# A change to a kernel

A Trainium2 kernel in raw Bass. Each change is traced through the code before it is run; then its result is given, and at the end why.

## The inputs

From the reference program:

~~~python
kernel_name = 'mk_xattn_ffn_d1_seqx_r2_3bbf11'
~~~

The reference program's inputs, by name, type and shape:

~~~text
x: float32 [8, 512, 512]
ctx_1024: float32 [8, 512, 512]
mask_BxS2_bf1: bool [8, 512]
L0_xattn_Wq: float32 [512, 512]
L0_xattn_bq: float32 [512]
L0_xattn_Wk: float32 [512, 512]
L0_xattn_bk: float32 [512]
L0_xattn_Wv: float32 [512, 512]
L0_xattn_bv: float32 [512]
L0_xattn_Wo: float32 [512, 512]
L0_xattn_bo: float32 [512]
L0_ffn_Ws: float32 [512, 8]
L0_ffn_bs: float32 [8]
L0_ffn_W1: float32 [8, 512, 2048]
L0_ffn_b1: float32 [8, 2048]
L0_ffn_W2: float32 [8, 2048, 512]
L0_ffn_b2: float32 [8, 512]
~~~

## The kernel

This version passes the check below. Parts that the changes do not touch are left out, as marked.

~~~python
from contextlib import ExitStack
import concourse.bass as bass
from concourse import mybir
F32 = mybir.dt.float32
F32R = mybir.dt.float32r
BF16 = mybir.dt.bfloat16
F16 = mybir.dt.float16
I32 = mybir.dt.int32
U8 = mybir.dt.uint8
ALU = mybir.AluOpType
ACT = mybir.ActivationFunctionType
AX = mybir.AxisListType
P = 128
QUAD = 32
BANK = 512
MASKED = 2.0 ** 100
class Sem:
    def __init__(self, ctx, nc, name):
        self.sem = ctx.enter_context(nc.semaphore(name))
        self.count = 0
class Queues:
    def __init__(self):
        self.steps = {"pe": [], "act": [], "dve": [], "pool": [], "sp": []}
    def put(self, engine, waits, run, done=None, by=1):
        if done is not None:
            done.count += by
        self.steps[engine].append((list(waits), run, done, by))
        return None if done is None else (done, done.count)
    def emit(self, engine, handle):
        reached = {}
        for waits, run, done, by in self.steps[engine]:
            for sem, value in waits:
# ... lines 33 to 36 left out
            if done is not None:
                last.then_inc(done.sem, by)
def attention_moe_kernel(nc, x, ctx_in, mask, Wq, bq, Wk, bk, Wv, bv, Wo, bo,
                         Ws, bs, W1, b1, W2, b2, out, hn_rows, mask_rows):
    B, S, D = x.shape
    SK = ctx_in.shape[1]
    E = Ws.shape[1]
    F = W1.shape[2]
    DH = QUAD
    H = D // DH
    N = B * S
    K = N // E
    DC = D // P
    TB = S // P
    KT = SK // P
    NT = N // P
    HG = P // DH
    GB = H // HG
# ... lines 55 to 63 left out
    put = q.put
    with ExitStack() as top:
        def sem(name):
            return Sem(top, nc, name)
        def sb(scope, name, shape, dt=F32):
            return scope.enter_context(nc.sbuf_tensor(name, shape, dt))
        NGEN = 6
        ps_att = top.enter_context(nc.psum_tensor("ps_att", [P, BANK], F32))
        ps_den = top.enter_context(nc.psum_tensor("ps_den", [P, BANK], F32))
        ps_gen = [top.enter_context(nc.psum_tensor(f"ps_gen{i}", [P, BANK], F32)) for i in range(NGEN)]
        ident = sb(top, "ident", [P, P])
        probs = sb(top, "probs", [P, NT, E])
# ... lines 76 to 90 left out
        def take_bank():
            i = next(k for k in gen_order if k not in gen_open)
            gen_order.remove(i)
            gen_order.append(i)
            if i in gen_late:
                flush()
            waits, gen_free[i] = gen_free[i], []
            return i, waits
        s_gen = sem("s_gen")
        s_ev_act = sem("s_ev_act")
        s_ev_dve = sem("s_ev_dve")
        def raw(ap):
            return ap.bitcast(F32)
# ... lines 104 to 113 left out
        t_x1_all, t_hn_all = [], []
        with ExitStack() as p1:
# ... lines 116 to 124 left out
            xT = [sb(p1, f"xT_{k}", [P, DC, S], F32R) for k in ("hi", "lo")]
            cT = [sb(p1, f"cT_{k}", [P, DC, SK], F32R) for k in ("hi", "lo")]
# ... lines 127 to 132 left out
            NP_ = 6
            p_ring = [sb(p1, f"p_ring{i}", [P, S]) for i in range(NP_)]
            NX = 4
            x_in = [sb(p1, f"x_in{i}", [P, D]) for i in range(NX)]
            maxes = sb(p1, "maxes", [P, HG * TB])
            nmax = [sb(p1, f"nmax_{k}", [HG * TB, P], F32R) for k in ("hi", "lo")]
            rden = sb(p1, "rden", [P, S])
            att_n = sb(p1, "att_n", [P, S])
            oT = [sb(p1, f"oT_{k}", [P, GB, S], F32R) for k in ("hi", "lo")]
# ... lines 142 to 173 left out
            def store_split(bank, dst, view, bias, t_full, waits, stored, lo_waits=()):
                if bias is None:
                    t_hi = put("act", [t_full] + waits, lambda e: e.activation(dst[0], view, ACT.Copy), s_ev_act)
                else:
                    t_hi = put("act", [t_full, t_bias] + waits, lambda e: e.activation(
                        dst[0], view, ACT.Identity, bias=bias), s_ev_act)
                def lo():
                    w = [t_full, t_hi, *lo_waits] + waits
# ... lines 182 to 194 left out
            def load_tile(kind, b, t):
                engine, sems = ("sp", s_first_in) if b == 0 else ("pool", s_x_in)
# ... lines 197 to 199 left out
                tk = put(engine, x_in_free[slot], lambda e: e.dma_start(x_in[slot][:, :], src), sems[slot], 16)
# ... lines 201 to 205 left out
            def transpose_tile(kind, b, t):
# ... lines 207 to 209 left out
                def run(e):
                    for c in range(DC):
                        last = e.transpose(ps_gen[bank][:, c * P:(c + 1) * P], x_in[slot][:, c * P:(c + 1) * P], ident[:, :])
                    return last
                tf = put("pe", free + [tk, t_ident], run, s_gen)
                x_in_free[slot] = [tf]
                view = ps_gen[bank][:, :].rearrange("p (c t) -> p c t", c=DC)
# ... lines 217 to 236 left out
            def load_weight(w, src):
                def chunk(c):
                    slot = staged[0] % NP_
                    staged[0] += 1
                    t_in = put("sp", stage_free[slot], lambda e: e.dma_start(
# ... lines 242 to 246 left out
            def load_wo(c):
                slot = x_turn[0] % NX
                x_turn[0] += 1
                t_in = put("pool", x_in_free[slot], lambda e: e.dma_start(
# ... lines 251 to 283 left out
            bank, free = take_bank()
# ... lines 285 to 288 left out
            bank, free = take_bank()
# ... lines 290 to 302 left out
            def project_v(b, t):
                bank, free = take_bank()
# ... lines 305 to 319 left out
            def project_qk(w, g):
# ... lines 321 to 330 left out
                def finish(tf):
                    bank = held["bank"]
                    gen_open.discard(bank)
                    gen_order.remove(bank)
                    gen_order.append(bank)
                    (t_xT_read if w == "q" else t_cT_read)[:] = [tf]
                    n = ("q", "k").index(w) * DC + c4
                    store_split(bank, [qk[w, "hi"][:, :], qk[w, "lo"][:, :]], ps_gen[bank][:, :],
                                bias_cols[:, n:n + 1], tf, qk_free[w, "hi"], stack, qk_free[w, "lo"])
                def stack(*parts):
                    order = ("hi", "lo", "hi") if w == "q" else ("hi", "hi", "lo")
                    sems = {"hi": s_stack[k][w], "lo": s_stack_lo[k][w]}
                    for part in ("hi", "lo"):
                        for h in range(HG):
                            for r in range(3):
                                if order[r] != part:
                                    continue
                                put("pool" if w == "k" else "sp", [parts[("hi", "lo").index(part)], t_const] + stack_free[k],
                                    lambda e, h=h, r=r, part=part: e.dma_start(
                                        raw(dst[r * DH:(r + 1) * DH, h, :]), raw(qk[w, part][h * DH:(h + 1) * DH, :])), sems[part], 16)
                    t_hi_out, t_lo_out = [(sm, sm.count) for sm in sems.values()]
# ... lines 352 to 360 left out
                def part(i):
                    free = begin() if i == 0 else []
                    wh, wl = w_hi[w][:, i, cols], w_lo[w][:, i, cols]
                    mh, ml = src[0][:, i, :], src[1][:, i, :]
                    psum = ps_gen[held["bank"]][:, :]
                    def run(e):
                        e.matmul(psum, lhsT=wh, rhs=mh, start=(i == 0), stop=False)
                        e.matmul(psum, lhsT=wh, rhs=ml, start=False, stop=False)
                        return e.matmul(psum, lhsT=wl, rhs=mh, start=False, stop=(i == DC - 1))
                    tiles = t_tr["x" if w == "q" else "c", b]
                    assert len(tiles) == 2 * TB
                    waits = free + tiles + t_w[w] if i == 0 else []
                    tf = put("pe", waits, run, s_gen)
# ... lines 374 to 381 left out
            def row_max(g, h, t):
                bank, free = take_bank()
# ... lines 384 to 391 left out
            def max_rows(g):
                tf, tm = last_max[0]
                bank, free = take_bank()
                tt = put("pe", free + [tm, t_ident], lambda e: e.transpose(
                    ps_gen[bank][0:HG * TB, 0:P], maxes[:, :], ident[:, :]), s_gen)
                maxes_free[:] = [tt]
                view = ps_gen[bank][0:HG * TB, 0:P]
                t_hi = put("act", [tt] + nmax_free, lambda e: e.activation(nmax[0][:, :], view, ACT.Copy, scale=-1.0), s_ev_act)
                def lo():
# ... lines 401 to 417 left out
            def scores(g, kt, h):
                ks, qs = kst[g % NST], qst[g % NST]
                slot = sc_turn[0] % NP_
                bank, free = take_bank()
# ... lines 422 to 439 left out
            def attend(g, kt, psum):
                b, c4 = divmod(g, GB)
                slots = [p_slot[g, kt, h] for h in range(HG)]
                def run(e):
                    for h in range(HG):
                        w = v_sb[:, kt, (c4 * HG + h) * DH:(c4 * HG + h + 1) * DH] if psum is ps_att else ones[:, :]
                        last = e.matmul(psum[h * DH:(h + 1) * DH, :], lhsT=w, rhs=p_ring[slots[h][0]][:, :],
                                        start=(kt == 0), stop=(kt == KT - 1))
                    return last
# ... lines 449 to 467 left out
                def split_output():
                    tn = tr[0]
                    bias = bias_cols[:, 2 * DC + c4:2 * DC + c4 + 1]
                    free = list(oT_free)
                    th = put("act", [tn, t_bias] + free, lambda e: e.activation(
                        oT[0][:, c4, :], att_n[:, :], ACT.Identity, bias=bias), s_oh)
                    def lo():
                        tl = put("dve", [tn, th] + free, lambda e: e.scalar_tensor_tensor(
# ... lines 476 to 494 left out
            def output_sum(b, t, chunks):
# ... lines 496 to 498 left out
                bank, free = held_out[b, t]
                cols = slice(t * P, (t + 1) * P)
                def run(e):
                    for c in chunks:
                        oh, ol = oT[0][:, c, cols], oT[1][:, c, cols]
                        wh, wl = w_hi["o"][:, c, :], w_lo["o"][:, c, :]
                        e.matmul(ps_gen[bank][:, :], lhsT=oh, rhs=wh, start=(c == 0), stop=False)
                        e.matmul(ps_gen[bank][:, :], lhsT=oh, rhs=wl, start=False, stop=False)
                        last = e.matmul(ps_gen[bank][:, :], lhsT=ol, rhs=wh, start=False, stop=(c == GB - 1))
                    return last
                return put("pe", free + t_oT[b, chunks[-1]] + t_w["o"], run, s_gen)
            def output_tile(b, t, chunks=tuple(range(GB))):
# ... lines 511 to 515 left out
                bank, _ = held_out[b, t]
# ... lines 517 to 531 left out
            def route_tile(b, t):
                n = b * TB + t
                slot, th, tsh = t_hn[n]
                bank, free = take_bank()
                def run(e):
                    for c in range(DC):
                        last = e.transpose(ps_gen[bank][:, c * P:(c + 1) * P], x_in[slot][:, c * P:(c + 1) * P], ident[:, :])
                    return last
# ... lines 540 to 546 left out
            def logits_tile(b, t):
                n = b * TB + t
                bank, free = take_bank()
                own = hnT_of(n)
                def run(e):
                    for c in range(DC):
                        last = e.matmul(ps_gen[bank][c * QUAD:(c + 1) * QUAD, 0:P], lhsT=ws_sb[:, c, :], rhs=own[:, c, :],
                                        start=True, stop=True)
                    return last
                tf = put("pe", free + [held_hnT[n], t_bias_in, t_ws0], run, s_gen)
                lgT = own[:, 0, :]
                held_lg[n] = put("act", [tf], lambda e: e.activation(
                    lgT, ps_gen[bank][:, 0:P], ACT.Copy), s_ev_act)
                gen_free[bank] = [held_lg[n]]
            def logits_back(b, t):
                n = b * TB + t
                bank, free = take_bank()
                tf = put("pe", free + [held_lg[n]], lambda e: e.transpose(ps_gen[bank][:, 0:P], hnT_of(n)[:, 0, :], ident[:, :]), s_gen)
                hnT_free[:] = [tf]
                parts = ps_gen[bank][:, 0:P].rearrange("p (c w) -> p w c", w=QUAD)[:, 0:E, :]
                ts = put("dve", [tf], lambda e: e.reduce_sum(probs[:, n, :], parts, AX.X), s_ev_dve)
                gen_free[bank] = [ts]
                tl = put("dve", [ts], lambda e: e.tensor_tensor(probs[:, n, :], probs[:, n, :], bs_b[:, :], ALU.add), s_lg)
                if t == TB - 1:
                    softmax_rows(b, tl)
            def softmax_rows(b, t):
                v = probs[:, b * TB:(b + 1) * TB, :]
                def wide(a):
                    return a[:, :].rearrange("p (t a) -> p t a", a=1).to_broadcast([P, TB, E])
                t = put("dve", [t], lambda e: e.reduce_max(rt_max[:, :], v, AX.X), s_lg)
                t = put("dve", [t], lambda e: e.tensor_tensor(v, v, wide(rt_max), ALU.subtract), s_lg)
                t = put("act", [t], lambda e: e.activation(v, v, ACT.Exp), s_hnT)
                t = put("dve", [t], lambda e: e.reduce_sum(rt_sum[:, :], v, AX.X), s_lg)
                t = put("dve", [t], lambda e: e.reciprocal(rt_sum[:, :], rt_sum[:, :]), s_lg)
                t = put("dve", [t], lambda e: e.tensor_tensor(v, v, wide(rt_sum), ALU.mult), s_lg)
                rows = hn_rows[b * S:(b + 1) * S, D:D + E].rearrange("(t p) e -> p t e", p=P)
                put("sp", [t], lambda e: e.dma_start(rows, v), s_probs_store, 16)
# ... lines 584 to 586 left out
            def place(a, b, steps):
                for k, step in enumerate(steps):
                    places.append((a + (b - a) * (k + 0.5) / len(steps), step))
# ... lines 590 to 607 left out
            for b in range(B - 1):
                at = (b + 1) * GB + 0.5
                for step, shift in ((load_residual, -0.24), (add_bias, -0.12), (output_tile, 0.0), (route_tile, 0.15),
                                    (logits_tile, 0.21), (logits_back, 0.27)):
                    place(at + shift, at + shift + 0.52, each(step, b))
            place(0.0, 0.3, [lambda c=c: load_wo(c) for c in range(DC)])
            place(0.4, 0.85, [lambda c=c: wo_steps[c]() for c in range(DC)])
            places.sort(key=lambda p: p[0])
            for step in project_qk("k", 0) + project_qk("q", 0) + project_qk("k", 1) + project_qk("q", 1) :
                step()
# ... lines 618 to 625 left out
            def fill(time):
# ... lines 627 to 629 left out
                while places and places[0][0] < time:
                    places.pop(0)[1]()
            for i in range(NG):
                for kt in range(KT):
# ... lines 634 to 637 left out
                    fill(time[0])
                    if before[0] >= 0:
                        attend(*before, ps_att)
                    fill(time[1])
                    if before[0] >= 0:
                        attend(*before, ps_den)
                    scores(i, kt, 2)
                    fill(time[2])
                    scores(i, kt, 3)
                    fill(time[3])
                    fill(time[4])
# ... lines 649 to 652 left out
            for t in range(TB):
                add_bias(B - 1, t)
            attend(NG - 1, KT - 1, ps_att)
            attend(NG - 1, KT - 1, ps_den)
            for t in range(TB):
                output_sum(B - 1, t, tuple(range(GB - 1)))
            while soon:
                soon.pop(0)()
            flush()
            for t in range(TB):
                output_tile(B - 1, t, (GB - 1,))
                if t > 0:
                    route_tile(B - 1, t - 1)
                flush()
            route_tile(B - 1, TB - 1)
            for f in (logits_tile, logits_back):
                for t in range(TB):
                    f(B - 1, t)
            t_probs = (s_lg, s_lg.count)
            t_x1_all = [(s_x1_store, s_x1_store.count)]
# ... lines 673 to 842 stand in the diff
            t_in, t_sp = {}, {}
            def load_piece(n):
                ex, j = pieces[n]
                r = n % NR
                w1v = W1[ex, :, j * FB:(j + 1) * FB].rearrange("(c p) f -> p c f", p=P)
                w2v = W2[ex, j * FB:(j + 1) * FB, :].rearrange("(c p) d -> p c d", p=P)
# ... lines 849 to 871 stand in the diff
            def transpose_rows(ex, tt):
                slot = (ex % 2) * TT + tt
                k = tt % 2
                psum = ps_tr[k]
                def run(e):
                    for c in range(DC):
                        last = e.transpose(psum[:, c * P:(c + 1) * P], rows[slot][:, c * P:(c + 1) * P], ident[:, :])
                    return last
                tf = put("pe", tr_free[k] + [t_rows[ex, tt]] + t_part2, run, s_gen)
                view = psum[:, :].rearrange("p (c t) -> p c t", c=DC)
                dst = [d[:, :, tt * P:(tt + 1) * P] for d in hT[ex % 2]]
                th = put("act", [tf] + hT_free[ex % 2], lambda e: e.activation(dst[0], view, ACT.Copy), s_ev_act)
                tl = put("dve", [tf, th] + hT_free[ex % 2], lambda e: e.tensor_tensor(dst[1], view, raw(dst[0]), ALU.subtract), s_ev_dve)
                tr_free[k] = [th, tl]
                t_hT[ex] = [th, tl]
            s_gfree = [[], []]
            t_gel = {}
            def up(ex, j):
                n = ex * NPIECE + j // 2
                w = w1s[n % NS]
                col = slice((j % 2) * P, (j % 2 + 1) * P)
                k = j % 2
                hh = hT[ex % 2]
                tf = put("pe", up_free[k] + [t_sp[n][0]] + t_hT[ex], lambda e: three(
                    ps_up[k][:, :], [((w[0][:, c, col], w[1][:, c, col]), (hh[0][:, c, :], hh[1][:, c, :])) for c in range(DC)], e), s_up)
                if j % 2:
                    split_free[n % NS][0] = [tf]
                if j == NF - 1:
                    hT_free[ex % 2] = [tf]
                bias = b1_cols[:, ex * NF + j:ex * NF + j + 1]
                tg = put("act", [tf, t_b1] + s_gfree[k], lambda e: e.activation(
                    gel[k][:, :], ps_up[k][:, :], ACT.Gelu_apprx_tanh, bias=bias), s_gelu)
                th = put("act", [tf, t_b1] + s_gfree[k], lambda e: e.activation(
                    gel_s[k][0][:, :], ps_up[k][:, :], ACT.Gelu_apprx_tanh, bias=bias), s_gelu)
                up_free[k] = [th]
                tl = put("dve", [th], lambda e: e.tensor_tensor(
                    gel_s[k][1][:, :], gel[k][:, :], raw(gel_s[k][0][:, :]), ALU.subtract), s_gel_lo)
                t_gel[ex, j] = [th, tl]
            def down(ex, j):
# ... lines 911 to 918 stand in the diff
                        e.matmul(ps_y[tt], lhsT=gh, rhs=wh, start=(j == 0), stop=False)
# ... lines 920 to 931 stand in the diff
            t_b2 = {}
            def load_b2(ex):
                k = ex % 2
                t_b2[ex] = put("sp", b2_free[k] + t_part2 + t_part1, lambda e: e.dma_start(
                    b2_b[k][:, :], b2[ex:ex + 1, :].to_broadcast([P, D])), s_b2[k], 16)
            t_added = [list(t_x1_all)]
            def finish(ex, tf):
                k = ex % 2
                before = t_added[0]
# ... lines 941 to 947 stand in the diff
                        y_out[tt][:, :], y_sb[tt][:, :], ACT.Copy, scale=rows[slot][:, D + ex:D + ex + 1]), s_y)
                    y_sb_free[tt] = [to]
                    rows_free[slot] = [to]
                    ta = put("pool", [to] + before, lambda e, tt=tt: e.indirect_dma_start(
                        out_tok, bass.IndirectOffsetOnAxis(ap=idx[:, ex, tt:tt + 1], axis=0),
                        y_out[tt][:, :], None, compute_op=ALU.add), s_add[tt], 16)
                    y_out_free[tt] = [ta]
# ... lines 955 to 970 stand in the diff
            up(0, 0)
            for i, (ex, j) in enumerate(order):
# ... lines 973 to 978 stand in the diff
                        load_piece(n + NR)
                    if n + 2 < len(pieces):
# ... lines 981 to 991 stand in the diff
            def _(e):
                q.emit("sp", e)
            @block.gpsimd
            def _(e):
                q.emit("pool", e)
            @block.scalar
            def _(e):
                q.emit("act", e)
            @block.vector
            def _(e):
                q.emit("dve", e)
            @block.tensor
            def _(e):
                q.emit("pe", e)
_INS = ['x', 'ctx_1024', 'mask_BxS2_bf1', 'L0_xattn_Wq', 'L0_xattn_bq', 'L0_xattn_Wk', 'L0_xattn_bk', 'L0_xattn_Wv',
        'L0_xattn_bv', 'L0_xattn_Wo', 'L0_xattn_bo', 'L0_ffn_Ws', 'L0_ffn_bs', 'L0_ffn_W1', 'L0_ffn_b1', 'L0_ffn_W2',
        'L0_ffn_b2']
def kernel(**inputs):
    import numpy as np
    import concourse.bacc as bacc
# ... lines 1012 to 1014 left out
    for name in _INS:
        a = np.ascontiguousarray(inputs[name])
        arrays[f"in_{name}"] = a
        args.append(nc.dram_tensor(f"in_{name}", a.shape, mybir.dt.from_np(a.dtype), kind="ExternalInput").ap())
# ... lines 1019 to 1026 left out
~~~

## The check

Each version is built for the chip and then run in the instruction-level simulator with its race detector on. The run must end, and the outputs must be finite and agree with the reference within bounds. A version can fail by a data race, a semaphore race, a deadlock, NaN or inf, wrong values, a read of memory that it has not written, or a refusal by the build. The simulator fills memory that was never written with NaN and refuses most reads of bytes that still belong to an earlier tile.

## Change 1, to the kernel above

~~~diff
--- before.py
+++ after.py
@@ -673,170 +673,23 @@
             t_hn_all = [(s, s.count) for s in (s_hn_store, s_probs_store)]
             t_part1 = [(s, s.count) for s in (s_gen, s_st, s_av, s_ev_act, s_ev_dve, s_exp, s_oh, s_ol, s_nrm, s_rd,
                                               s_norm, s_hnT, s_lg, s_x1)] + t_x1_all + t_hn_all
-        gate_stack = top
-        idx = sb(gate_stack, "idx", [P, E, K // P], I32)
-        HALF = E // 2
-        A_N, B_N = QUAD, K // QUAD
-        with ExitStack() as p2:
-            s_go = sem("s_go")
-            pT = sb(p2, "pT", [P, 2 * P])
-            expert_of = sb(p2, "expert_of", [P, E])
-            same = sb(p2, "same", [P, P], BF16)
-            tri = sb(p2, "tri", [P, P], BF16)
-            ones_h = sb(p2, "ones_h", [P, P], BF16)
-            ones_f = sb(p2, "ones_f", [P, P])
-            junk = sb(p2, "junk", [P, 2 * P], BF16)
-            cnt = sb(p2, "cnt", [P, 1], F32)
-            cnt_h = sb(p2, "cnt_h", [P, 1], BF16)
-            thr = sb(p2, "thr", [P, 1], I32)
-            cand = sb(p2, "cand", [P, 1], I32)
-            okc = sb(p2, "okc", [P, 1])
-            thr_d = sb(p2, "thr_d", [P, E])
-            thr_b = sb(p2, "thr_b", [P, E])
-            marks = sb(p2, "marks", [P, 2, NT, E], BF16)
-            tot = [sb(p2, f"tot{i}", [P, 2, NT, E]) for i in range(2)]
-            first = sb(p2, "first", [P, 2, NT, E])
-            slot_f = sb(p2, "slot_f", [P, NT, E])
-            slot_e = sb(p2, "slot_e", [P, NT, E])
-            slot_i = sb(p2, "slot_i", [P, NT, E], I32)
-            sa = sb(p2, "sa", [P, NT, E], I32)
-            sbb = sb(p2, "sbb", [P, NT, E], I32)
-            sa_h = sb(p2, "sa_h", [P, NT, E], F16)
-            sb_h = sb(p2, "sb_h", [P, NT, E], F16)
-            iota = sb(p2, "iota", [P, QUAD], F16)
-            tok = sb(p2, "tok", [P, NT], F16)
-            hot_a = sb(p2, "hot_a", [P, NT * E, A_N], F16)
-            hot_b = sb(p2, "hot_b", [P, NT * E, B_N], F16)
-            s_c2, s_sel, s_cnt, s_tot2 = sem("s_c2"), sem("s_sel"), sem("s_cnt"), sem("s_tot2")
-            def dve(waits, run):
-                return put("dve", waits, run, s_sel)
-            TOK0 = N // 2
-            put("pool", t_part1, lambda e: e.iota(iota[:, :], pattern=[[1, QUAD]], base=0, channel_multiplier=0,
-                                                  allow_small_or_imprecise_dtypes=True), s_c2)
-            put("pool", [(s_c2, s_c2.count)], lambda e: e.iota(tok[:, :], pattern=[[P, NT]], base=-TOK0, channel_multiplier=1,
-                                             allow_small_or_imprecise_dtypes=True), s_c2)
-            put("pool", [(s_c2, s_c2.count)], lambda e: e.memset(ones_h[:, :], 1.0), s_c2)
-            put("pool", [(s_c2, s_c2.count)], lambda e: e.memset(ones_f[:, :], 1.0), s_c2)
-            t = (s_c2, s_c2.count)
-            put("pool", [t], lambda e: e.affine_select(out=tri[:, :], in_=ones_h[:, :], compare_op=ALU.is_ge, fill=0.0,
-                                                       base=0, pattern=[[1, P]], channel_multiplier=-1), s_c2)
-            t_c2 = (s_c2, s_c2.count)
-            t = dve(t_part1, lambda e: e.reduce_max(expert_of[:, :], ident[:, :].rearrange("p (t e) -> p e t", e=E), AX.X))
-            t_same = dve([t], lambda e: e.tensor_copy(
-                same[:, :].rearrange("p (t e) -> p t e", e=E),
-                expert_of[:, :].rearrange("p (a e) -> p a e", a=1).to_broadcast([P, P // E, E])))
-            t_thr0 = dve([], lambda e: e.memset(thr[:, :], 0))
-            bank, free = take_bank()
-            def run(e):
-                for r in range(2):
-                    last = e.transpose(ps_gen[bank][:, r * P:(r + 1) * P],
-                                       probs[:, r * 16:(r + 1) * 16, :].rearrange("p t e -> p (t e)"), ident[:, :])
-                return last
-            t = put("pe", free + t_part1, run, s_gen)
-            t_pT = dve([t], lambda e: e.tensor_copy(pT[:, :], ps_gen[bank][:, 0:2 * P]))
-            t_thr = t_thr0
-            for bit in range(29, -1, -1):
-                t = dve([t_thr], lambda e, bit=bit: e.tensor_single_scalar(cand[:, :], thr[:, :], 1 << bit, ALU.bitwise_or))
-                t = dve([t, t_pT], lambda e: e.tensor_scalar(
-                    junk[:, :], pT[:, :], cand[:, 0:1].bitcast(F32), 0.0, ALU.is_ge, ALU.add, accum_out=cnt[:, :]))
-                t = dve([t], lambda e: e.tensor_copy(cnt_h[:, :], cnt[:, :]))
-                t = put("pe", [t, t_same], lambda e: e.matmul(ps_den[:, 0:1], lhsT=same[:, :], rhs=cnt_h[:, :], start=True, stop=True), s_cnt)
-                t = dve([t], lambda e: e.scalar_tensor_tensor(
-                    okc[:, :], ps_den[:, 0:1], float(K), cand[:, :].bitcast(F32), ALU.is_ge, ALU.mult))
-                t_thr = dve([t], lambda e: e.tensor_tensor(thr[:, :].bitcast(F32), thr[:, :].bitcast(F32), okc[:, :], ALU.max))
-            t = dve([t_thr], lambda e: e.tensor_scalar(thr_d[:, :], ident[:, 0:E], thr[:, 0:1].bitcast(F32), None, ALU.mult))
-            t = put("pe", [t, t_c2], lambda e: e.matmul(ps_den[:, 0:E], lhsT=ones_f[:, :], rhs=thr_d[:, :], start=True, stop=True), s_cnt)
-            t = dve([t], lambda e: e.tensor_copy(thr_b[:, :], ps_den[:, 0:E]))
-            wide_thr = thr_b[:, :].rearrange("p (a e) -> p a e", a=1).to_broadcast([P, NT, E])
-            dve([t], lambda e: e.tensor_tensor(marks[:, 0, :, :], probs[:, :, :], wide_thr, ALU.is_gt))
-            t_marks = dve([], lambda e: e.tensor_tensor(marks[:, 1, :, :], probs[:, :, :], wide_thr, ALU.is_equal))
-            flat = marks[:, :, :, :].rearrange("p m t e -> p (m t e)")
-            t_in = put("pe", [t_marks, t_c2], lambda e: e.matmul(ps_att[:, :], lhsT=tri[:, :], rhs=flat, start=True, stop=True), s_tot2)
-            t_tt = put("pe", [], lambda e: e.matmul(ps_den[:, :], lhsT=ones_h[:, :], rhs=flat, start=True, stop=True), s_tot2)
-            merged = "p m t e -> p (m t e)"
-            t = dve([t_tt], lambda e: e.tensor_copy(tot[0][:, :, :, :].rearrange(merged), ps_den[:, :]))
-            t_first = dve([t], lambda e: e.tensor_copy(first[:, :, :, :], tot[0][:, :, :, :]))
-            t = t_first
-            step, cur = 1, 0
-            while step < NT:
-                a, b_ = tot[cur], tot[1 - cur]
-                dve([t], lambda e, a=a, b_=b_, s=step: e.tensor_copy(b_[:, :, 0:s, :], a[:, :, 0:s, :]))
-                t = dve([], lambda e, a=a, b_=b_, s=step: e.tensor_tensor(
-                    b_[:, :, s:NT, :], a[:, :, s:NT, :], a[:, :, 0:NT - s, :], ALU.add))
-                step, cur = 2 * step, 1 - cur
-            run_tot, rank = tot[cur], tot[1 - cur]
-            t = dve([t], lambda e: e.tensor_tensor(first[:, :, :, :], run_tot[:, :, :, :], first[:, :, :, :], ALU.subtract))
-            t = dve([t, t_in], lambda e: e.tensor_tensor(rank[:, :, :, :].rearrange(merged), ps_att[:, :], first[:, :, :, :].rearrange(merged), ALU.add))
-            above = run_tot[:, 0, NT - 1:NT, :].to_broadcast([P, NT, E])
-            t = dve([t], lambda e: e.tensor_tensor(slot_e[:, :, :], rank[:, 1, :, :], above, ALU.add))
-            t = dve([t], lambda e: e.tensor_tensor(slot_e[:, :, :], slot_e[:, :, :], marks[:, 1, :, :], ALU.mult))
-            t = dve([t], lambda e: e.tensor_tensor(slot_f[:, :, :], rank[:, 0, :, :], marks[:, 0, :, :], ALU.mult))
-            t = dve([t], lambda e: e.tensor_tensor(slot_f[:, :, :], slot_f[:, :, :], slot_e[:, :, :], ALU.add))
-            t = dve([t], lambda e: e.tensor_scalar(slot_i[:, :, :], slot_f[:, :, :], -1.0, None, ALU.add))
-            dve([t], lambda e: e.tensor_single_scalar(sa[:, :, :], slot_i[:, :, :], A_N - 1, ALU.bitwise_and))
-            t = dve([], lambda e: e.tensor_single_scalar(sbb[:, :, :], slot_i[:, :, :], 5, ALU.arith_shift_right))
-            dve([t], lambda e: e.tensor_copy(sa_h[:, :, :], sa[:, :, :]))
-            t = dve([], lambda e: e.tensor_copy(sb_h[:, :, :], sbb[:, :, :]))
-            def spread(a, n):
-                return a[:, :, :].rearrange("p t e -> p (t e)").rearrange("p (c a) -> p c a", a=1).to_broadcast([P, NT * E, n])
-            def count(n):
-                return iota[:, 0:n].rearrange("p (a n) -> p a n", a=1).to_broadcast([P, NT * E, n])
-            t_b = dve([t, t_c2], lambda e: e.tensor_tensor(hot_b[:, :, :], spread(sb_h, B_N), count(B_N), ALU.is_equal))
-            view = hot_b[:, :, :].rearrange("p (t e) b -> p t (e b)", e=E)
-            t_b = dve([t_b], lambda e: e.tensor_tensor(
-                view, view, tok[:, :].rearrange("p (t a) -> p t a", a=1).to_broadcast([P, NT, E * B_N]), ALU.mult))
-            t_a = dve([], lambda e: e.tensor_tensor(hot_a[:, :, :], spread(sa_h, A_N), count(A_N), ALU.is_equal))
-            t_idx = None
-            for hf in range(2):
-                psum = ps_gen[hf]
-                def run(e, hf=hf, psum=psum):
-                    for n in range(NT):
-                        c = slice(n * E + hf * HALF, n * E + (hf + 1) * HALF)
-                        last = e.matmul(psum[:, 0:HALF * B_N], lhsT=hot_a[:, c, :].rearrange("p e a -> p (e a)"),
-                                        rhs=hot_b[:, c, :].rearrange("p e b -> p (e b)"), start=(n == 0), stop=(n == NT - 1))
-                    return last
-                t = put("pe", [t_a, t_b, t_pT], run, s_cnt)
-                for e4 in range(HALF):
-                    for r in range(P // QUAD):
-                        srcv = psum[e4 * QUAD:(e4 + 1) * QUAD, e4 * B_N + r:(e4 + 1) * B_N:P // QUAD]
-                        t_idx = dve([t], lambda e, srcv=srcv, r=r, k=hf * HALF + e4: e.tensor_scalar(
-                            idx[r * QUAD:(r + 1) * QUAD, k, :], srcv, float(TOK0), None, ALU.add))
         FB = 2 * P
         NPIECE = F // FB
         NF = F // P
         TT = K // P
         with ExitStack() as p3:
             NR, NS = 3, 3
+            idx = sb(p3, "idx", [P, E, TT], I32)
             w1_raw = [sb(p3, f"w1_raw{i}", [P, DC, FB]) for i in range(NR)]
             w2_raw = [sb(p3, f"w2_raw{i}", [P, 2, D]) for i in range(NR)]
             w1s = [[sb(p3, f"w1_{k}{i}", [P, DC, FB], F32R) for k in ("hi", "lo")] for i in range(NS)]
             w2s = [[sb(p3, f"w2_{k}{i}", [P, 2, D], F32R) for k in ("hi", "lo")] for i in range(NS)]
             rows = [sb(p3, f"rows{i}", [P, ROW]) for i in range(2 * TT)]
-            hT = [[sb(p3, f"hT_{k}{i}", [P, DC, K], F32R) for k in ("hi", "lo")] for i in range(2)]
-            gel = [sb(p3, f"gel{i}", [P, K]) for i in range(2)]
-            gel_s = [[sb(p3, f"gel_{k}{i}", [P, K], F32R) for k in ("hi", "lo")] for i in range(2)]
-            b2_b = [sb(p3, f"b2_b{i}", [P, D]) for i in range(2)]
-            y_sb = [sb(p3, f"y_sb{i}", [P, D]) for i in range(TT)]
-            y_out = [sb(p3, f"y_out{i}", [P, D]) for i in range(TT)]
             b1_raw = sb(p3, "b1_raw", [P, P])
             b1_cols = sb(p3, "b1_cols", [P, P])
-            t_part2 = [t_idx, (s_cnt, s_cnt.count), (s_tot2, s_tot2.count), t_c2]
             s_w1_in = [sem(f"s_w1_in{i}") for i in range(NR)]
             s_w2_in = [sem(f"s_w2_in{i}") for i in range(NR)]
-            s_b1, s_b2 = sem("s_b1"), [sem(f"s_b2{i}") for i in range(2)]
-            s_split = sem("s_split")
-            s_rows = [sem(f"s_rows{i}") for i in range(2 * TT)]
-            s_up, s_gelu, s_gel_lo, s_down = sem("s_up"), sem("s_gelu"), sem("s_gel_lo"), sem("s_down")
-            s_yb, s_y, s_add = sem("s_yb"), sem("s_y"), [sem(f"s_add{i}") for i in range(TT)]
-            ps_up = ps_gen
-            ps_y = [p[:, :] for p in ps_gen[2:2 + TT]]
-            ps_tr = [ps_att, ps_den]
-            up_free, tr_free = [[], []], [[], []]
-            y_free = [[] for _ in range(TT)]
-            t_b1in = put("sp", t_part2 + t_part1, lambda e: e.dma_start(b1_raw[:, :], b1.rearrange("e (j p) -> (e j) p", p=P)), s_b1, 16)
-            t = put("pe", [t_b1in] + t_part2, lambda e: e.transpose(ps_att[:, 0:P], b1_raw[:, :], ident[:, :]), s_gen)
-            t_b1 = put("dve", [t], lambda e: e.tensor_copy(b1_cols[:, :], ps_att[:, 0:P]), s_ev_dve)
-            tr_free[0] = [t_b1]
+            s_split, s_split_act, s_split_pool = sem("s_split"), sem("s_split_act"), sem("s_split_pool")
             raw_free = [[] for _ in range(NR)]
             split_free = [[[], []] for _ in range(NS)]
             pieces = [(e, j) for e in range(E) for j in range(NPIECE)]
@@ -849,23 +702,183 @@
                 ta = put("sp", raw_free[r], lambda e: e.dma_start(w1_raw[r][:, :, :], w1v), s_w1_in[r], 16)
                 tb = put("sp", raw_free[r], lambda e: e.dma_start(w2_raw[r][:, :, :], w2v), s_w2_in[r], 16)
                 t_in[n] = (ta, tb)
+            def split_early(n):
+                got = []
+                for k, (rw, sp_) in enumerate(((w1_raw[n], w1s[n]), (w2_raw[n], w2s[n]))):
+                    th = put("act", [t_in[n][k]] + t_part1, lambda e, rw=rw, sp_=sp_: e.activation(
+                        sp_[0][:, :, :], rw[:, :, :], ACT.Copy), s_split_act)
+                    tl = put("pool", [th], lambda e, rw=rw, sp_=sp_: e.tensor_tensor(
+                        sp_[1][:, :, :], rw[:, :, :], raw(sp_[0][:, :, :]), ALU.subtract), s_split_pool)
+                    got.append(tl)
+                raw_free[n] = [tl]
+                t_sp[n] = got
             def split_piece(n):
                 r, s = n % NR, n % NS
                 got = []
                 for k, (rw, sp_) in enumerate(((w1_raw[r], w1s[s]), (w2_raw[r], w2s[s]))):
-                    th = put("dve", [t_in[n][k]] + split_free[s][k] + t_part2, lambda e, rw=rw, sp_=sp_: e.tensor_copy(
+                    th = put("dve", [t_in[n][k]] + split_free[s][k], lambda e, rw=rw, sp_=sp_: e.tensor_copy(
                         sp_[0][:, :, :], rw[:, :, :]), s_split)
                     tl = put("dve", [th], lambda e, rw=rw, sp_=sp_: e.tensor_tensor(
                         sp_[1][:, :, :], rw[:, :, :], raw(sp_[0][:, :, :]), ALU.subtract), s_split)
                     got.append(tl)
                 raw_free[r] = [tl]
                 t_sp[n] = got
+            q.steps["sp"].append((t_part1, lambda e: None, None, 0))
+            for n in range(NR):
+                load_piece(n)
+            HALF = E // 2
+            A_N, B_N = QUAD, K // QUAD
+            TOK0 = N // 2
+            STEP_BITS = 2
+            SHIFTS = range(30 - STEP_BITS, -1, -STEP_BITS)
+            NCAND = 1 << STEP_BITS
+            s_c2, s_sel, s_cnt, s_tot2 = sem("s_c2"), sem("s_sel"), sem("s_cnt"), sem("s_tot2")
+            p2 = ExitStack()
+            pT = sb(p2, "pT", [P, 2 * P])
+            expert_of = sb(p2, "expert_of", [P, E])
+            same = sb(p2, "same", [P, P])
+            tri = sb(p2, "tri", [P, P], BF16)
+            ones_h = sb(p2, "ones_h", [P, P], BF16)
+            ones_f = sb(p2, "ones_f", [P, P])
+            junk = sb(p2, "junk", [P, NCAND, 2 * P], BF16)
+            cnt = sb(p2, "cnt", [P, NCAND])
+            offsets = sb(p2, "offsets", [P, len(SHIFTS), NCAND], I32)
+            steps_of = sb(p2, "steps_of", [P, NCAND], I32)
+            thr = sb(p2, "thr", [P, 1], I32)
+            cand = sb(p2, "cand", [P, NCAND], I32)
+            okc = sb(p2, "okc", [P, NCAND])
+            thr_d = sb(p2, "thr_d", [P, E])
+            thr_b = sb(p2, "thr_b", [P, E])
+            marks = sb(p2, "marks", [P, NT, 2, E], BF16)
+            above = sb(p2, "above", [P, E])
+            slot_f = sb(p2, "slot_f", [P, NT, E])
+            slot_e = sb(p2, "slot_e", [P, NT, E])
+            slot_i = sb(p2, "slot_i", [P, NT, E], I32)
+            sa = sb(p2, "sa", [P, NT, E], I32)
+            sbb = sb(p2, "sbb", [P, NT, E], I32)
+            sa_h = sb(p2, "sa_h", [P, NT * E], F16)
+            sb_h = sb(p2, "sb_h", [P, NT * E], F16)
+            tok = sb(p2, "tok", [P, NT * E], F16)
+            hot_a = sb(p2, "hot_a", [P, NT * E, A_N], F16)
+            hot_b = sb(p2, "hot_b", [P, B_N, NT * E], F16)
+            def dve(waits, run):
+                return put("dve", waits, run, s_sel)
+            def pool(waits, run):
+                return put("pool", waits, run, s_c2)
+            t = pool(t_part1, lambda e: e.iota(tok[:, :].rearrange("p (t e) -> p t e", e=E), pattern=[[P, NT], [0, E]], base=-TOK0,
+                                               channel_multiplier=1, allow_small_or_imprecise_dtypes=True))
+            t_steps = pool([t], lambda e: e.iota(steps_of[:, :], pattern=[[1, NCAND]], base=0, channel_multiplier=0))
+            pool([t], lambda e: e.memset(ones_f[:, :], 1.0))
+            t = pool([t], lambda e: e.memset(ones_h[:, :], 1.0))
+            t_c2 = pool([t], lambda e: e.affine_select(out=tri[:, :], in_=ones_h[:, :], compare_op=ALU.is_ge, fill=0.0,
+                                                       base=0, pattern=[[1, P]], channel_multiplier=-1))
+            t = dve(t_part1, lambda e: e.reduce_max(expert_of[:, :], ident[:, :].rearrange("p (t e) -> p e t", e=E), AX.X))
+            t_same = dve([t], lambda e: e.tensor_copy(
+                same[:, :].rearrange("p (t e) -> p t e", e=E),
+                expert_of[:, :].rearrange("p (a e) -> p a e", a=1).to_broadcast([P, P // E, E])))
+            dve([], lambda e: e.memset(thr[:, :], 0))
+            dve([], lambda e: e.memset(cnt[:, :], float(K)))
+            for k, shift in enumerate(SHIFTS):
+                t_thr = dve([t_steps], lambda e, k=k, shift=shift: e.tensor_single_scalar(
+                    offsets[:, k, :], steps_of[:, :], shift, ALU.logical_shift_left))
+            split_early(0)
+            split_early(1)
+            bank, free = take_bank()
+            def run(e):
+                for r in range(2):
+                    last = e.transpose(ps_gen[bank][:, r * P:(r + 1) * P],
+                                       probs[:, r * 16:(r + 1) * 16, :].rearrange("p t e -> p (t e)"), ident[:, :])
+                return last
+            t = put("pe", free + t_part1, run, s_gen)
+            t_pT = dve([t], lambda e: e.tensor_copy(pT[:, :], ps_gen[bank][:, 0:2 * P]))
+            for k, shift in enumerate(SHIFTS):
+                t = dve([t_thr], lambda e, k=k: e.tensor_tensor(
+                    cand[:, :], offsets[:, k, :], thr[:, :].to_broadcast([P, NCAND]), ALU.bitwise_or))
+                for j in range(1, NCAND):
+                    t_n = dve([t, t_pT], lambda e, j=j: e.tensor_scalar(
+                        junk[:, j, :], pT[:, :], cand[:, j:j + 1].bitcast(F32), 0.0, ALU.is_ge, ALU.add, accum_out=cnt[:, j:j + 1]))
+                t = put("pe", [t_n, t_same], lambda e: e.matmul(ps_den[:, 0:NCAND], lhsT=same[:, :], rhs=cnt[:, :], start=True, stop=True), s_cnt)
+                t = dve([t], lambda e: e.scalar_tensor_tensor(
+                    okc[:, :], ps_den[:, 0:NCAND], float(K), cand[:, :].bitcast(F32), ALU.is_ge, ALU.mult))
+                t_thr = dve([t], lambda e: e.reduce_max(thr[:, :].bitcast(F32), okc[:, :], AX.X))
+            t = dve([t_thr], lambda e: e.tensor_scalar(thr_d[:, :], ident[:, 0:E], thr[:, 0:1].bitcast(F32), None, ALU.mult))
+            t = put("pe", [t, t_c2], lambda e: e.matmul(ps_den[:, 0:E], lhsT=ones_f[:, :], rhs=thr_d[:, :], start=True, stop=True), s_cnt)
+            t = dve([t], lambda e: e.tensor_copy(thr_b[:, :], ps_den[:, 0:E]))
+            wide_thr = thr_b[:, :].rearrange("p (a e) -> p a e", a=1).to_broadcast([P, NT, E])
+            dve([t], lambda e: e.tensor_tensor(marks[:, :, 0, :], probs[:, :, :], wide_thr, ALU.is_gt))
+            t_marks = dve([], lambda e: e.tensor_tensor(marks[:, :, 1, :], probs[:, :, :], wide_thr, ALU.is_equal))
+            def run(e):
+                for n in range(NT):
+                    last = e.matmul(ps_den[:, 0:E], lhsT=ones_h[:, :], rhs=marks[:, n, 0, :], start=(n == 0), stop=(n == NT - 1))
+                return last
+            t_above = put("pe", [t_marks, t_c2], run, s_tot2)
+            def run(e):
+                e.matmul(ps_att[:, :], lhsT=tri[:, :], rhs=marks[:, :, :, :].rearrange("p t m e -> p (t m e)"), start=True, stop=False)
+                for n in range(NT - 1):
+                    last = e.matmul(ps_att[:, (n + 1) * 2 * E:], lhsT=ones_h[:, :],
+                                    rhs=marks[:, n:n + 1, :, :].rearrange("p t m e -> p t (m e)").to_broadcast([P, NT - 1 - n, 2 * E]),
+                                    start=False, stop=(n == NT - 2))
+                return last
+            t_rank = put("pe", [], run, s_tot2)
+            rank = ps_att[:, :].rearrange("p (t m e) -> p t m e", m=2, e=E)
+            t = dve([t_above], lambda e: e.tensor_copy(above[:, :], ps_den[:, 0:E]))
+            wide_above = above[:, :].rearrange("p (a e) -> p a e", a=1).to_broadcast([P, NT, E])
+            t_e = dve([t, t_rank], lambda e: e.tensor_tensor(slot_e[:, :, :], rank[:, :, 1, :], wide_above, ALU.add))
+            t_f = dve([], lambda e: e.tensor_tensor(slot_f[:, :, :], rank[:, :, 0, :], marks[:, :, 0, :], ALU.mult))
+            t = dve([t_e], lambda e: e.tensor_tensor(slot_e[:, :, :], slot_e[:, :, :], marks[:, :, 1, :], ALU.mult))
+            t = dve([t, t_f], lambda e: e.scalar_tensor_tensor(slot_i[:, :, :], slot_f[:, :, :], -1.0, slot_e[:, :, :], ALU.add, ALU.add))
+            t_a = dve([t], lambda e: e.tensor_single_scalar(sa[:, :, :], slot_i[:, :, :], A_N - 1, ALU.bitwise_and))
+            t_b = dve([], lambda e: e.tensor_single_scalar(sbb[:, :, :], slot_i[:, :, :], 5, ALU.arith_shift_right))
+            t_a = dve([t_a], lambda e: e.tensor_copy(sa_h[:, :], sa[:, :, :].rearrange("p t e -> p (t e)")))
+            t_b = dve([t_b], lambda e: e.tensor_copy(sb_h[:, :], sbb[:, :, :].rearrange("p t e -> p (t e)")))
+            for a in range(A_N):
+                dve([t_a], lambda e, a=a: e.tensor_single_scalar(hot_a[:, :, a], sa_h[:, :], float(a), ALU.is_equal))
+            for n in range(B_N):
+                t_hot = dve([t_b, t_c2], lambda e, n=n: e.scalar_tensor_tensor(
+                    hot_b[:, n, :], sb_h[:, :], float(n), tok[:, :], ALU.is_equal, ALU.mult))
+            t_idx = {}
+            for hf in range(2):
+                psum = ps_gen[hf]
+                def run(e, hf=hf, psum=psum):
+                    for n in range(NT):
+                        c = slice(n * E + hf * HALF, n * E + (hf + 1) * HALF)
+                        last = e.matmul(psum[:, 0:HALF * B_N], lhsT=hot_a[:, c, :].rearrange("p e a -> p (e a)"),
+                                        rhs=hot_b[:, :, c].rearrange("p b e -> p e b"), start=(n == 0), stop=(n == NT - 1))
+                    return last
+                t = put("pe", [t_hot, t_pT], run, s_cnt)
+                for e4 in range(HALF):
+                    for r in range(P // QUAD):
+                        srcv = psum[e4 * QUAD:(e4 + 1) * QUAD, e4 * B_N + r:(e4 + 1) * B_N:P // QUAD]
+                        k = hf * HALF + e4
+                        t_idx[k] = dve([t], lambda e, srcv=srcv, r=r, k=k: e.tensor_scalar(
+                            idx[r * QUAD:(r + 1) * QUAD, k, :], srcv, float(TOK0), None, ALU.add))
+            t_part2 = [t_idx[E - 1], (s_cnt, s_cnt.count), (s_tot2, s_tot2.count), t_c2]
+            p2.close()
+            hT = [[sb(p3, f"hT_{k}{i}", [P, DC, K], F32R) for k in ("hi", "lo")] for i in range(2)]
+            gel = [sb(p3, f"gel{i}", [P, K]) for i in range(2)]
+            gel_s = [[sb(p3, f"gel_{k}{i}", [P, K], F32R) for k in ("hi", "lo")] for i in range(2)]
+            b2_b = [sb(p3, f"b2_b{i}", [P, D]) for i in range(2)]
+            y_sb = [sb(p3, f"y_sb{i}", [P, D]) for i in range(TT)]
+            y_out = [sb(p3, f"y_out{i}", [P, D]) for i in range(TT)]
+            s_b1, s_b2 = sem("s_b1"), [sem(f"s_b2{i}") for i in range(2)]
+            s_rows = [sem(f"s_rows{i}") for i in range(2 * TT)]
+            s_up, s_gelu, s_gel_lo, s_down = sem("s_up"), sem("s_gelu"), sem("s_gel_lo"), sem("s_down")
+            s_yb, s_y, s_add = sem("s_yb"), sem("s_y"), [sem(f"s_add{i}") for i in range(TT)]
+            ps_up = ps_gen
+            ps_y = [p[:, :] for p in ps_gen[2:2 + TT]]
+            ps_tr = [ps_att, ps_den]
+            up_free, tr_free = [[], []], [[], []]
+            y_free = [[] for _ in range(TT)]
+            t_b1in = put("sp", t_part1, lambda e: e.dma_start(b1_raw[:, :], b1.rearrange("e (j p) -> (e j) p", p=P)), s_b1, 16)
+            t = put("pe", [t_b1in] + t_part2, lambda e: e.transpose(ps_att[:, 0:P], b1_raw[:, :], ident[:, :]), s_gen)
+            t_b1 = put("dve", [t], lambda e: e.tensor_copy(b1_cols[:, :], ps_att[:, 0:P]), s_ev_dve)
+            tr_free[0] = [t_b1]
             rows_free = [[] for _ in range(2 * TT)]
             t_rows = {}
             def gather(ex):
                 for tt in range(TT):
                     slot = (ex % 2) * TT + tt
-                    t_rows[ex, tt] = put("pool", rows_free[slot] + [t_idx] + t_hn_all + t_part2, lambda e, slot=slot, tt=tt: e.indirect_dma_start(
+                    t_rows[ex, tt] = put("pool", rows_free[slot] + [t_idx[ex]] + t_hn_all, lambda e, slot=slot, tt=tt: e.indirect_dma_start(
                         rows[slot][:, :], None, hn_rows[:, :], bass.IndirectOffsetOnAxis(ap=idx[:, ex, tt:tt + 1], axis=0)), s_rows[slot], 16)
             hT_free = [[], []]
             t_hT = {}
@@ -911,8 +924,8 @@
                 n = ex * NPIECE + j // 2
                 w = w2s[n % NS]
                 k = j % 2
-                def run(e):
-                    for tt in range(TT):
+                def run(e, tiles=range(TT)):
+                    for tt in tiles:
                         c = slice(tt * P, (tt + 1) * P)
                         gh, gl = gel_s[k][0][:, c], gel_s[k][1][:, c]
                         wh, wl = w[0][:, j % 2, :], w[1][:, j % 2, :]
@@ -920,12 +933,14 @@
                         e.matmul(ps_y[tt], lhsT=gh, rhs=wl, start=False, stop=False)
                         last = e.matmul(ps_y[tt], lhsT=gl, rhs=wh, start=False, stop=(j == NF - 1))
                     return last
-                waits = [w for f in y_free for w in f] if j == 0 else []
-                tf = put("pe", waits + t_gel[ex, j] + [t_sp[n][1]], run, s_down)
+                groups = [[tt] for tt in range(TT)] if j in (0, NF - 1) else [range(TT)]
+                tf = [put("pe", (y_free[g[0]] if j == 0 else []) + t_gel[ex, j] + [t_sp[n][1]],
+                          lambda e, g=g: run(e, g), s_down) for g in groups]
+                done, tf = tf, tf[-1]
                 s_gfree[k] = [tf]
                 if j % 2:
                     split_free[n % NS][1] = [tf]
-                return tf
+                return done
             b2_free = [[], []]
             y_sb_free = [[] for _ in range(TT)]
             y_out_free = [[] for _ in range(TT)]
@@ -941,7 +956,7 @@
                 mine = []
                 for tt in range(TT):
                     slot = k * TT + tt
-                    ty = put("dve", [tf, t_b2[ex]] + y_sb_free[tt], lambda e, tt=tt: e.tensor_tensor(
+                    ty = put("dve", [tf[tt], t_b2[ex]] + y_sb_free[tt], lambda e, tt=tt: e.tensor_tensor(
                         y_sb[tt][:, :], ps_y[tt], b2_b[k][:, :], ALU.add), s_yb)
                     y_free[tt] = [ty]
                     to = put("act", [ty] + y_out_free[tt], lambda e, tt=tt, slot=slot: e.activation(
@@ -955,16 +970,10 @@
                     mine.append(ta)
                 b2_free[k] = [ty]
                 t_added[0] = mine
-            for n in range(NR):
-                if n == 0:
-                    q.steps["sp"].append(([*t_part1, *t_part2], lambda e: None, None, 0))
-                load_piece(n)
             gather(0)
             load_b2(0)
-            split_piece(0)
             for tt in range(TT):
                 transpose_rows(0, tt)
-            split_piece(1)
             gather(1)
             load_b2(1)
             order = [(ex, j) for ex in range(E) for j in range(NF)]
@@ -973,6 +982,8 @@
                 if i + 1 < len(order):
                     up(*order[i + 1])
                 tf = down(ex, j)
+                if j == NF - 1:
+                    finish(ex, tf)
                 if j % 2 == 1:
                     n = i // 2
                     if n + NR < len(pieces):
@@ -981,11 +992,9 @@
                         split_piece(n + 2)
                 if ex + 1 < E and NF - 6 <= j < NF - 2:
                     transpose_rows(ex + 1, j - (NF - 6))
-                if j == NF - 1:
-                    finish(ex, tf)
-                    if ex + 2 < E:
-                        gather(ex + 2)
-                        load_b2(ex + 2)
+                if j == NF - 1 and ex + 2 < E:
+                    gather(ex + 2)
+                    load_b2(ex + 2)
             q.steps["pool"].append((t_added[0], lambda e: None, None, 0))
         with nc.Block() as block:
             @block.sync
~~~

### Trace

1. Hunks in order.
- Hunk 1: the routing phase leaves its place. `idx` moves from `top` to `p3`. The `hT`, `gel`, `b2_b` and `y_*` tiles move later. Semaphores `s_split_act` and `s_split_pool` appear.
- Hunk 2: `split_early` (ACT and Pool) is new and `split_piece` drops `t_part2`. The loads of pieces 0-2 move ahead of routing. Routing is rewritten: 2-bit search, `offsets`, four-column `cnt`/`cand`, ranks accumulated in `ps_att`, and `hot_a`/`hot_b` built by column. `p2` closes inside `p3`. `gather` waits on `t_idx[ex]`.
- Hunks 3-4: `down` gives one ticket per `tt` when j is 0 or NF-1; `finish` uses `tf[tt]`.
- Hunks 5-6: the late loads and splits go; `finish` moves ahead of load and split.

2. Sizes. `r * 16:(r + 1) * 16` with 128 columns gives E=8 and NT=32, so N=4096 and K=512. DC is 4 by the 512-column bank, TT=4, and B_N=16. `b1_raw` with 128 rows gives NF=16, NPIECE=8.

3. Space. In `p3` before `p2`: raw 24 KiB, splits 48 KiB, rows about 16 KiB, and small tiles. `p2`: `hot_a` 16 KiB, `hot_b` 8 KiB, and about 13 KiB more. After `p2.close()`: `hT` 32, `gel` and `gel_s` 12, `b2_b` 4, `y_*` 16, which is 64 KiB. Since 64 exceeds 37, the peak is the old `p3` sum. `p2` was opened last and is closed first, so the nesting is last-in, first-out.

4. Does anything in the reused `p2` bytes get written early? `load_b2` waits on `t_part2`. `hT` hi waits on a PE transpose that waits on `t_part2`. `gel` is written after an `up` matmul that follows on PE. `t_part2` holds `t_idx[E - 1]`, the last `s_sel` count, plus `s_cnt`, `s_tot2` and `t_c2`, so every reader in routing is covered.

5. Early `p3` writes over `p1` bytes. The SP step waits on `t_part1` before `load_piece(0..2)`. ACT in `split_early` lists `t_part1`; Pool and DVE each waited on it at their first routing step. `rows` is written by Pool DMAs after that wait. `split_piece(2)` on DVE writes `w1s[2]`, outside `p2`, so the dropped `t_part2` guarded nothing there.

6. `split_early`: `th` waits on `t_in[n][k]`, `tl` on `th`. `raw_free[n] = [tl]` is the second Pool count, which covers the first and both ACT reads. Pool and ACT touch SBUF only. `up` reads `t_sp[n][0]`, `down` reads `t_sp[n][1]`; both are tickets. `load_piece(3)` waits on `raw_free[0]`. No cycle: Pool waits on ACT, ACT on SP loads and part 1.

7. Pool counts: `tok` 1, `steps_of` 2, `ones_f` 3, `ones_h` 4, `tri` 5. The `offsets` ops wait for 2, `affine_select` for 4, `t_c2` is 5. Each consumer's wait covers its producer.

8. Search. `SHIFTS` is 28, 26, ..., 0: 15 trips for bits 29 to 0, the old range. Trip 0 candidates are 0, 0x10000000, 0x20000000 and 0x30000000, finite floats. At shift 22 the greatest is 0x3FC00000, which is 1.5. Is column 0 of `cnt` safe? It holds 512 and the `same` matmul gives 16*512=8192, so `okc[:, 0]` is the present `thr`. Counts fall as candidates rise, so `reduce_max` takes the largest that passes. `same` and `cnt` are both fp32, a legal pair.

9. Hazards in that loop. Does DVE overwrite `cnt` while PE reads it? `okc` waits on the PE ticket, `t_thr` on `okc`, the next `cand` on `t_thr`. PE rewrites `ps_den` only after `t_n`, which is after DVE's read. On trip 0 the `thr` and `cnt` memsets have lower `s_sel` counts than `t_thr`. `t_n` is the third scan's count and covers all three `accum_out` writes.

10. Threshold and marks. `ident[:, 0:E]` times `thr` keeps partitions 0-7, as before. `t_marks` counts both mark ops. `t_above` overwrites `ps_den[:, 0:E]` after `t_marks`, itself after the `thr_b` copy.

11. Ranks. The first matmul has `start=True` over all 512 columns. By the Trainium skill's PSUM page that overwrites and sets each bit, so later matmuls without start add. Trip n=0: output columns 16:512 (496), rhs 31 copies of 16. Trip 15: columns 256:512, 16 copies. Trip 30: columns 496:512, one copy. All counts agree. Only the last has stop; that page gives it no hardware effect, and DVE waits on `t_rank`. The result is the inclusive count in the tile plus totals of earlier tiles, the old `rank`. A stride-zero 3-D moving operand against a 2-D output has equal element counts; whether the builder wants equal shapes is not shown.

12. Banks: while PE writes `ps_att`, DVE reads `ps_den`, another bank. `slot_e` waits on `t_rank`; the following `slot_f` op on DVE stands behind that wait. Each has one PSUM input and one SBUF input, which VectorE permits.

13. Slots. `slot_i` is `(slot_f - 1) + slot_e`; an unmarked token gives -1, whose `sbb` is -1 and matches no n. A slot of 512 or more has `sbb` at least 16, no match either. Slot 511: a=31, b=15, so r=3 and tt=3, partition 127. `tok` spans -2048 to 2047, exact in fp16, and `TOK0` restores it.

14. `hot_a` writes column a for 0..31, covering all bytes; `hot_b` does n 0..15. `t_hot` counts them all, and its `t_c2` wait covers `tok`. The rhs `p e b` view is 4 by 16, matching 64 output columns in e-then-b order, as the `srcv` slices expect. `ps_gen[0]` and `[1]` are free by `t_pT` and `t_part1`.

15. `gather(0)` waits on `t_idx[0]`, the r=3 count for expert 0, while DVE writes other columns of `idx`. Disjoint bytes. `t_hn_all` still guards `hn_rows`.

16. `down`: at j=0 group `[tt]` waits on `y_free[tt]`, at j=15 each group gives its own ticket, and `finish` reads bank `2 + tt` after it while PE writes the next bank. `lambda e, g=g` binds the group. `s_gfree` and `split_free` take the last ticket, covering all groups. Middle trips return a one-item list that nobody indexes. `finish` ahead of `split_piece` makes DVE wait for `down`, whose inputs are queued earlier, so no cycle. Lines 941 to 943 of `finish` stand outside the diff, but its changed use takes a list of four.

17. Weighing. No certain fault found. The riskiest new accesses are the broadcast accumulation into `ps_att`, closed by `start=True` over the whole bank and the wait on `t_rank`, and the early weight loads, closed by the SP step on `t_part1`. What remains is builder acceptance of 3-D moving operands and of a Pool subtract into F32R. The forecast is that this version passes.

Verdict before the run: it passes the check (chance of passing: 82 in 100).

### Result

The version passed the check.

## Why change 1 passed

A near version failed with a data race:

~~~text
RaceCondition: Single-core race (core 0)
WRITE(junk) without proper synchronization with prior op WRITE(junk) which is DVE instruction #1300, but this WRITE is only synchronized with DVE instructions through #1299.
Prior Instruction I-8063 : DVE TensorScalarPtr wait:S[s_sel]>=21 out=[dt.bfloat16@junk_set:[[256, 128], [1, 256]], dt.float32@cnt_set+1:[[4, 128], [1, 1]]] in=[dt.float32@pT_set:[[256, 128], [1, 256]], dt.float32@cand_set+1:[[4, 128], [1, 1]], 0] op0=AluOpType.is_ge reverse0=False op1=AluOpType.add reverse1=False apply_transpose=False is_tensor_scalar_addr=False is_scalar_tensor_tensor=False is_tensor_tensor_scan=False negate_second_output=False  update:S[s_sel]++1
[cut]
~~~

From that version to this one:

~~~diff
--- before.py
+++ after.py
@@ -741,5 +741,5 @@
             ones_h = sb(p2, "ones_h", [P, P], BF16)
             ones_f = sb(p2, "ones_f", [P, P])
-            junk = sb(p2, "junk", [P, 2 * P], BF16)
+            junk = sb(p2, "junk", [P, NCAND, 2 * P], BF16)
             cnt = sb(p2, "cnt", [P, NCAND])
             offsets = sb(p2, "offsets", [P, len(SHIFTS), NCAND], I32)
@@ -797,5 +797,5 @@
                 for j in range(1, NCAND):
                     t_n = dve([t, t_pT], lambda e, j=j: e.tensor_scalar(
-                        junk[:, :], pT[:, :], cand[:, j:j + 1].bitcast(F32), 0.0, ALU.is_ge, ALU.add, accum_out=cnt[:, j:j + 1]))
+                        junk[:, j, :], pT[:, :], cand[:, j:j + 1].bitcast(F32), 0.0, ALU.is_ge, ALU.add, accum_out=cnt[:, j:j + 1]))
                 t = put("pe", [t_n, t_same], lambda e: e.matmul(ps_den[:, 0:NCAND], lhsT=same[:, :], rhs=cnt[:, :], start=True, stop=True), s_cnt)
                 t = dve([t], lambda e: e.scalar_tensor_tensor(
~~~

The easiest place to break was the new inner loop. Its three scans, j = 1 to 3, each wait on `[t, t_pT]` and not on one another. Each writes a full scratch result as well as its count. The shape `[P, NCAND, 2 * P]` with `junk[:, j, :]` gives each scan its own bytes, and `cnt[:, j:j + 1]` does the same for the counts.

Reuse in the next trip is ordered: `t_n` is the third count, PE waits on it, then follow `okc`, `t_thr`, the new `cand`, and the scans that wait on that `cand`.

The near version wrote all three to `junk[:, :]`. Its message names a `junk` write synchronized only through DVE #1299 against the prior `junk` write, #1300. The prior one outputs to `cnt_set+1` (j = 1) and waits for `s_sel` 21: 4 setup operations, 15 `offsets`, the `pT` copy, the first `cand`. The later write is likely j = 2.

The deciding rule comes from the message: queue order on DVE does not order two writes to the same bytes; a wait or an explicit drain must. The old kernel had one scan per bit in a serial chain, so its single `junk` was safe. Nothing reads `junk`, so harm on a chip from the near version is unclear and not run.

The trace in hindsight. The forecast was right. The deciding risk, three unordered scans sharing scratch, was never examined: step 9 closes `cnt`, `ps_den` and the memsets but omits `junk`.

False steps:
- Step 1, "Hunks 3-4: `down` … `finish` uses `tf[tt]`" and "Hunks 5-6: the late loads". The diff has eight hunks; `tf[tt]` is in the fifth, and the loads and loop edits are in the sixth to eighth.
- Step 16, "Lines 941 to 943 of `finish` stand outside the diff". The fifth hunk begins at 941 and prints `mine = []`, the `tt` loop and `slot`.

The pass settles, for the builder and simulator, step 11's doubt over the broadcast moving operand and step 17's over the Pool subtract into F32R.

To carry over. When one VectorE operation per trip becomes several that share a wait, check every output of each, including throwaway scratch written beside an `accum_out`, for separate bytes or a wait or an explicit drain between the writes.
